# Finer steps in the shared schedule of the fused AdaLN and FFN kernel: the soma branch moved next to its gate with a two-buffer tile, and the Vector, Scalar and GpSimd parts of several steps given places of their own

A Trainium2 kernel in raw Bass, reviewed for correctness before it was run.

## The reference

~~~python
import numpy as np
import jax
import jax.numpy as jnp
def _softmax(x, axis=-1):
    return jax.nn.softmax(x, axis=axis)
def _gelu(x):
    return jax.nn.gelu(x, approximate=True)
def _silu(x):
    return jax.nn.silu(x)
def _sigmoid(x):
    return jax.nn.sigmoid(x)
def _layernorm(x, axis=-1, eps=1e-05):
    m = jnp.mean(x, axis=axis, keepdims=True)
    v = jnp.var(x, axis=axis, keepdims=True)
    return (x - m) / jnp.sqrt(v + eps)
def _scatter_add(tgt, idx, src, axis=0):
    return tgt.at[idx].add(src)
def _segment_sum(src, seg, n):
    return jax.ops.segment_sum(src, seg, n)
kernel_name = 'mk_adaln_ffn_d1_seqx_r8_1b29ed'
def setup_inputs(seed: int=0):
    np.random.seed(seed)
    _w = jnp.asarray
    def _rec_inputs():
        import jax
        import jax.numpy as jnp
        _rk = jax.random.key(seed)
        x = 7.22e-05 + 1 * jax.random.normal(jax.random.fold_in(_rk, 1), (128, 32, 128), jnp.float32)
        _lenS = 32 - jax.random.randint(jax.random.fold_in(_rk, 7), (128,), 0, max(1, 32 // 4) + 1, jnp.int32)
        _lenS2 = 32 - jax.random.randint(jax.random.fold_in(_rk, 8), (128,), 0, max(1, 32 // 4) + 1, jnp.int32)
        condB_tauraws = -5.74692 + 0.777674 * jax.random.normal(jax.random.fold_in(_rk, 11), (128,), jnp.float32)
        cond_256 = -0.000235209 + 0.019331 * jax.random.normal(jax.random.fold_in(_rk, 12), (128, 32), jnp.float32)
        condB_bn2 = jnp.zeros((128,), jnp.float32)
        cond_1024 = -4.10585e-05 + 0.0199478 * jax.random.normal(jax.random.fold_in(_rk, 14), (128, 128), jnp.float32)
        return (x, condB_tauraws, cond_256, condB_bn2, cond_1024)
    x, condB_tauraws, cond_256, condB_bn2, cond_1024 = _rec_inputs()
    def _L0_cond_setup():
        import jax, jax.numpy as jnp
        import numpy as np
        import math
        B, T, E, D = (4, 256, 128, 4)
        def _tau_init(t):
            a = 0.1 ** (1.0 / max(t - 1, 1))
            tt = -math.log(max(a, 1e-10))
            return math.log(math.exp(tt) - 1 + 1e-10)
        def causal_ema(b, tau_raw):
            alpha = jnp.exp(-jax.nn.softplus(tau_raw)).astype(b.dtype)
            def step(h, bt):
                h = alpha * h + bt
                return (h, h)
            h0 = jnp.zeros((b.shape[0], b.shape[2]), b.dtype)
            _, hs = jax.lax.scan(step, h0, jnp.swapaxes(b, 0, 1))
            return jnp.swapaxes(hs, 0, 1)
        key = jax.random.key(seed)
        ks = jax.random.split(key, 10)
        s = 0.02
        return {'x': jax.random.normal(ks[0], (B, T, E), jnp.float32), 'tau_ctx': jnp.float32(_tau_init(max(T // 2, 4))), 'tau_raws': jnp.array([_tau_init(max(T // 2 ** i, 2)) for i in range(D)], jnp.float32), 'Wg': jax.random.normal(ks[1], (E, 2 * E), jnp.float32) * s, 'bg': jnp.full((E,), -0.5, jnp.float32), 'Wn1': jax.random.normal(ks[2], (E // 4, E), jnp.float32) * s, 'bn1': jnp.zeros((E // 4,), jnp.float32), 'Wn2': jax.random.normal(ks[3], (D, E // 4), jnp.float32) * s, 'bn2': jnp.zeros((D,), jnp.float32), 'blend': jax.random.normal(ks[4], (D, E), jnp.float32) * s, 'Wsoma': jax.random.normal(ks[5], (E, E), jnp.float32) * s, 'bsoma': jnp.zeros((E,), jnp.float32), 'Wtemp': jax.random.normal(ks[6], (E, E), jnp.float32) * s, 'btemp': jnp.zeros((E,), jnp.float32), 'Wout': jax.random.normal(ks[7], (E, E), jnp.float32) * s, 'gamma': jnp.ones((E,), jnp.float32), 'beta': jnp.zeros((E,), jnp.float32)}
    _L0_cond_all = _L0_cond_setup()
    _L0_cond_in = {k: v for k, v in _L0_cond_all.items() if k in ('tau_ctx', 'Wg', 'bg', 'Wn1', 'bn1', 'Wsoma', 'bsoma', 'Wtemp', 'btemp', 'Wout', 'gamma', 'beta')}
    del _L0_cond_all
    def _L0_ffn_setup():
        import jax, jax.numpy as jnp
        import numpy as np
        CAPACITY_FACTOR = 0.5
        key = jax.random.key(seed)
        ks = jax.random.split(key, 5)
        B, S, D, F = (4, 512, 128, 512)
        scale_in = 1.0 / np.sqrt(D)
        scale_ff = 1.0 / np.sqrt(F)
        return {'hidden_states': jax.random.normal(ks[0], (B, S, D), dtype=jnp.float32), 'w_router': jax.random.normal(ks[1], (D,), dtype=jnp.float32) * scale_in, 'W1': jax.random.normal(ks[2], (D, F), dtype=jnp.float32) * scale_in, 'b1': jnp.zeros((F,), dtype=jnp.float32), 'W2': jax.random.normal(ks[3], (F, D), dtype=jnp.float32) * scale_ff, 'b2': jnp.zeros((D,), dtype=jnp.float32)}
    _L0_ffn_all = _L0_ffn_setup()
    _L0_ffn_in = {k: v for k, v in _L0_ffn_all.items() if k in ('w_router', 'W1', 'b1', 'W2', 'b2')}
    del _L0_ffn_all
    return {'x': x, 'condB_tauraws': condB_tauraws, 'cond_256': cond_256, 'condB_bn2': condB_bn2, 'cond_1024': cond_1024, 'L0_cond_tau_ctx': _L0_cond_in['tau_ctx'], 'L0_cond_Wg': _L0_cond_in['Wg'], 'L0_cond_bg': _L0_cond_in['bg'], 'L0_cond_Wn1': _L0_cond_in['Wn1'], 'L0_cond_bn1': _L0_cond_in['bn1'], 'L0_cond_Wsoma': _L0_cond_in['Wsoma'], 'L0_cond_bsoma': _L0_cond_in['bsoma'], 'L0_cond_Wtemp': _L0_cond_in['Wtemp'], 'L0_cond_btemp': _L0_cond_in['btemp'], 'L0_cond_Wout': _L0_cond_in['Wout'], 'L0_cond_gamma': _L0_cond_in['gamma'], 'L0_cond_beta': _L0_cond_in['beta'], 'L0_ffn_w_router': _L0_ffn_in['w_router'], 'L0_ffn_W1': _L0_ffn_in['W1'], 'L0_ffn_b1': _L0_ffn_in['b1'], 'L0_ffn_W2': _L0_ffn_in['W2'], 'L0_ffn_b2': _L0_ffn_in['b2']}
def reference(x, condB_tauraws, cond_256, condB_bn2, cond_1024, L0_cond_tau_ctx, L0_cond_Wg, L0_cond_bg, L0_cond_Wn1, L0_cond_bn1, L0_cond_Wsoma, L0_cond_bsoma, L0_cond_Wtemp, L0_cond_btemp, L0_cond_Wout, L0_cond_gamma, L0_cond_beta, L0_ffn_w_router, L0_ffn_W1, L0_ffn_b1, L0_ffn_W2, L0_ffn_b2):
    import jax
    import jax.numpy as jnp
    def _L0_cond_ref(x, tau_ctx, tau_raws, Wg, bg, Wn1, bn1, Wn2, bn2, blend, Wsoma, bsoma, Wtemp, btemp, Wout, gamma, beta):
        import jax, jax.numpy as jnp
        import numpy as np
        import math
        B, T, E, D = (4, 256, 128, 4)
        def _tau_init(t):
            a = 0.1 ** (1.0 / max(t - 1, 1))
            tt = -math.log(max(a, 1e-10))
            return math.log(math.exp(tt) - 1 + 1e-10)
        def causal_ema(b, tau_raw):
            alpha = jnp.exp(-jax.nn.softplus(tau_raw)).astype(b.dtype)
            def step(h, bt):
                h = alpha * h + bt
                return (h, h)
            h0 = jnp.zeros((b.shape[0], b.shape[2]), b.dtype)
            _, hs = jax.lax.scan(step, h0, jnp.swapaxes(b, 0, 1))
            return jnp.swapaxes(hs, 0, 1)
        ctx = causal_ema(x, tau_ctx)
        gate_in = jnp.concatenate([x, ctx], axis=-1)
        wg = jax.nn.sigmoid(jnp.einsum('btc,ec->bte', gate_in, Wg) + bg)
        gated = x * wg
        h1 = jax.nn.gelu(jnp.einsum('btc,hc->bth', x, Wn1) + bn1, approximate=False)
        mod = 0.5 + jax.nn.sigmoid(jnp.einsum('bth,dh->btd', h1, Wn2) + bn2)
        traces = jax.vmap(lambda tau, m: causal_ema(gated * m[..., None], tau))(tau_raws, jnp.moveaxis(mod, -1, 0))
        blend_w = jax.nn.softmax(blend, axis=0)
        temporal = jnp.einsum('dbtc,dc->btc', traces, blend_w)
        gate = jax.nn.sigmoid(jnp.einsum('btc,ec->bte', temporal, Wtemp) + btemp)
        soma = jax.nn.gelu(jnp.einsum('btc,ec->bte', x, Wsoma) + bsoma, approximate=False)
        out = jnp.einsum('btc,ec->bte', soma * gate, Wout)
        mu = out.mean(-1, keepdims=True)
        var = out.var(-1, keepdims=True)
        return (out - mu) / jnp.sqrt(var + 1e-05) * gamma + beta
    def _L0_ffn_ref(hidden_states, w_router, W1, b1, W2, b2):
        import jax, jax.numpy as jnp
        import numpy as np
        CAPACITY_FACTOR = 0.5
        B, S, D = hidden_states.shape
        k = int(S * CAPACITY_FACTOR)
        scores = jnp.einsum('bsd,d->bs', hidden_states, w_router)
        top_scores, top_idx = jax.lax.top_k(scores, k)
        weights = jax.nn.sigmoid(top_scores)
        selected = jnp.take_along_axis(hidden_states, top_idx[:, :, None], axis=1)
        h = jax.nn.gelu(jnp.einsum('bkd,df->bkf', selected, W1) + b1)
        processed = jnp.einsum('bkf,fd->bkd', h, W2) + b2
        update = weights[:, :, None] * processed
        def scatter_one(xb, ib, ub):
            return xb.at[ib].add(ub)
        output = jax.vmap(scatter_one)(hidden_states, top_idx, update)
        return output
    x = x + _L0_ffn_ref(_L0_cond_ref(x, L0_cond_tau_ctx, condB_tauraws, L0_cond_Wg, L0_cond_bg, L0_cond_Wn1, L0_cond_bn1, cond_256, condB_bn2, cond_1024, L0_cond_Wsoma, L0_cond_bsoma, L0_cond_Wtemp, L0_cond_btemp, L0_cond_Wout, L0_cond_gamma, L0_cond_beta), L0_ffn_w_router, L0_ffn_W1, L0_ffn_b1, L0_ffn_W2, L0_ffn_b2)
    return x
_drawn_inputs = setup_inputs
def setup_inputs(seed=0):
    import zlib
    import numpy as np
    out = dict(_drawn_inputs(seed))
    spreads = {'condB_bn2': (0.0, 2.0),
     'L0_cond_bg': (-0.5, 0.6),
     'L0_cond_bn1': (0.0, 2.0),
     'L0_cond_bsoma': (0.0, 0.1),
     'L0_cond_btemp': (0.0, 0.1),
     'L0_cond_gamma': (1.0, 0.2),
     'L0_cond_beta': (0.0, 0.1),
     'L0_ffn_b1': (0.0, 0.398),
     'L0_ffn_b2': (0.0, 0.1)}
    factors = {'condB_tauraws': 8.0, 'cond_256': 200.0, 'cond_1024': 200.0, 'L0_cond_Wn1': 200.0}
    for name, (base, spread) in spreads.items():
        noise = np.random.default_rng([zlib.crc32(name.encode()), seed]).standard_normal(out[name].shape)
        drawn = base * np.exp(spread * noise) if base else spread * noise
        out[name] = jnp.asarray(drawn.astype(out[name].dtype))
    for name, factor in factors.items():
        out[name] = (out[name] * factor).astype(out[name].dtype)
    return out
~~~

## The kernel before

This version passed the check below.

Parts that the change does not touch are left out, as marked.

~~~python
from contextlib import ExitStack
import concourse.bass as bass
from concourse import mybir
P = 128
B, T, E, D, F, HN = 128, 32, 128, 128, 512, 32
TOPK = T // 2
L = T // 2
NCH = T // L
BT = P // T
QT = 4
BQ = BT * QT
QUADS = (1, 2, 2, 2, 1)
BEFORE = tuple(sum(QUADS[:r]) for r in range(len(QUADS) + 1))
R = len(QUADS)
assert BEFORE[R] * BQ == B
NQ = max(QUADS)
NT = NQ * QT
COLS = NT * P
BR = NQ * BQ
SEL = BT * TOPK
NSEL = NT * SEL
NS = NSEL // P
NF = F // P
BANK = 512
SLOT = 2 * BANK
NSLOT = 4
OW = E + 2
NP = 3
ALU = mybir.AluOpType
ACT = mybir.ActivationFunctionType
AX_X = mybir.AxisListType.X
F32 = mybir.dt.float32
F32R = mybir.dt.float32r
BF16 = mybir.dt.bfloat16
REST = 6 * 16
WB = 7 * 16
def tiles(r):
    return QUADS[r] * QT
def per_quad(kind, r):
    return [(kind, r, k) for k in range(QUADS[r])]
def stage_a(r):
    return [("xt", r, 0), ("context", r, 0), ("soma", r, 0), ("h1", r, 0), ("wg", r, 0), ("mod", r, 0)]
def unit(r, *lags):
    return [("unit", r, lag) for lag in lags]
def stage_b(r):
    last = QUADS[r] - 1
    steps = [("split", r, 0), ("nat", r, 0)] + unit(r, 0, 12, 1, 15) + [("state", r, 0)] + unit(r, 2, 13)
    if last:
        steps += [("nat", r, 1)]
    steps += unit(r, 3, 14) + [("carry", r, 0)] + unit(r, 4, 11)
    if last:
        steps += [("state", r, 1)]
    steps += unit(r, 5, 10, 6)
    if last:
        steps += [("carry", r, 1)]
    return steps + unit(r, 9, 7, 8) + [("sum", r, 0)]
def stage_c1(r):
    return ([("gate", r, 0)] + per_quad("out", r) + [("var", r, 0), ("score", r, 0), ("rank", r, 0),
            ("normed", r, 0), ("rank", r, 1), ("pick", r, 0), ("residual", r, 0)])
def stage_c2(r):
    return [("gather", r, 0), ("up", r, 0), ("up", r, 1), ("down", r, 0), ("scatter", r, 0)]
def merged(a, b, start=0.0, end=1.0):
    out, n = [], 0
    for i, step in enumerate(a):
        out.append(step)
        while n < len(b) and start + (end - start) * (n + 0.5) / len(b) <= (i + 1) / len(a):
            out.append(b[n])
            n += 1
    return out + b[n:]
STEPS = ([("turn_a", 0, 0), ("xt", 0, 0), ("decay", 0, 0), ("context", 0, 0), ("soma", 0, 0), ("h1", 0, 0),
          ("turn_b", 0, 0), ("xt", 1, 0), ("alpha", 0, 0), ("wg", 0, 0), ("turn_c", 0, 0), ("mod", 0, 0),
          ("tables", 0, 0), ("context", 1, 0), ("turn_d", 0, 0)]
         + merged(stage_b(0), stage_a(1)[2:] + stage_a(2))
         + merged(stage_b(1), stage_a(3) + stage_a(4) + stage_c1(0), 0.0, 1.0)
         + merged(stage_b(2), stage_c2(0) + stage_c1(1) + stage_c2(1), 0.0, 1.0)
         + merged(stage_b(3), stage_c1(2) + stage_c2(2), 0.1, 1.0)
         + merged(stage_b(4), stage_c1(3) + stage_c2(3), 0.1, 1.0)
         + stage_c1(4) + stage_c2(4))
QUAD = [(r, k) for r in range(R) for k in range(QUADS[r])]
READERS = {"turn_a": 2, "turn_b": 2, "turn_c": 2, "turn_d": 2, "xt": 1, "soma": 1, "h1": 1, "wg": 1, "mod": 1,
           "nat": 2, "state": 1, "carry": 1, "unit": 1, "gate": 1, "out": 1, "gather": 2, "up": 2, "down": 1,
           "scatter": 1}
RING = [(s, i) for s in STEPS if s[0] in READERS for i in range(2 if s[0] == "state" else 1)]
USE = {u: n for n, u in enumerate(RING)}
def filled(step, i=0):
    return USE[step, i] // NSLOT + 1
def reads_before(step, i=0):
    n = USE[step, i]
    return sum(READERS[s[0]] for s, _ in RING[n % NSLOT:n:NSLOT])
def reads_after(step, i=0):
    return reads_before(step, i) + READERS[step[0]]
H1_LAST = {r % 2: r for kind, r, k in STEPS if kind == "mod"}
assert all(STEPS.index(("mod", r, 0)) < STEPS.index(("out", p, 0)) for p, r in H1_LAST.items())
assert max(STEPS.index(("context", r, 0)) for r in range(R)) < STEPS.index(("rank", 0, 0))
def adaln_ffn(nc, x, tau_raws, w_n2, b_n2, blend, tau_ctx, w_g, b_g, w_n1, b_n1, w_soma, b_soma,
              w_temp, b_temp, w_out, gamma, beta, w_router, w_1, b_1, w_2, b_2, out):
    with ExitStack() as ctx:
        def sb(name, shape, dt=F32):
            return ctx.enter_context(nc.sbuf_tensor(name, shape, dt))
        def sem(name):
            return ctx.enter_context(nc.semaphore(name))
        ring = ctx.enter_context(nc.psum_tensor("ring", [P, NSLOT, SLOT], F32))
# ... lines 103 to 135 left out
        tail = sb("tail", [P, D])
        rw = sb("rw", [P, 2])
        rsum = sb("rsum", [P, 2])
        rank_of = sb("rank_of", [P, SEL])
        before = sb("before", [P, T, T], BF16)
        x_nat = sb("x_nat", [P, B // BT, E])
        x_t = sb("x_t", [P, B * T])
        ctx_acc = sb("ctx_acc", [P, B * T])
        gm = sb("gm", [P, 2 * B * T])
        soma = sb("soma", [P, B * T])
        mod_hi, mod_lo = sb("mod_hi", [P, 2, COLS], F32R), sb("mod_lo", [P, 2, COLS], F32R)
        mod_nat = sb("mod_nat", [P, 2, QT, D])
        gated_nat = sb("gated_nat", [P, 2, QT, E])
        state = sb("state", [P, BT, QT, E])
        carried = sb("carried", [P, 2, BR, L])
        prod = sb("prod", [P, NP, SLOT])
        prod_res = sb("prod_res", [P, NT, E])
        o_sb = sb("o_sb", [P, 2, NT, OW])
        stats = sb("stats", [P, NT, 6])
        small = sb("small", [P, 10, NT])
        score = sb("score", [P, T])
        score_b = sb("score_b", [P, T])
        compared = sb("compared", [P, 2, T, T], BF16)
# ... lines 159 to 161 left out
        rank_n = sb("rank_n", [P, T])
        weight = sb("weight", [P, 2, NT])
        pick = sb("pick", [P, NT, SEL])
        pick_t = sb("pick_t", [P, NS, P])
        hid_t = sb("hid_t", [P, NSEL])
        down = sb("down", [P, NS, E])
        h1 = o_sb[0:HN].rearrange("p i n w -> p i (n w)")[:, :, 0:COLS]
        decayed = state[:, :, :, :].rearrange("p b n e -> p (b n) e")
        x_in = [sem(f"x_in{r}") for r in range(R)]
        wa_in, ba_in, tau_in, wb_in, rest_in = (sem(n) for n in ("wa_in", "ba_in", "tau_in", "wb_in", "rest_in"))
# ... lines 172 to 195 left out
        def slot(step, i=0):
            return ring[:, USE[step, i] % NSLOT, :]
        def cols_of(step):
            return slot(step)[:, 0:tiles(step[1]) * P]
        def full(step, i=0):
            return slot_full[USE[step, i] % NSLOT]
        def read(step, i=0):
            return slot_read[USE[step, i] % NSLOT]
        def tiles_of(buf, r):
            return buf[:, BEFORE[r] * QT:BEFORE[r + 1] * QT]
        def part(buf, r, first=0, last=None):
            last = tiles(r) * P if last is None else last
            return buf[:, BEFORE[r] * BANK + first:BEFORE[r] * BANK + last]
        def gated(r):
            return gm[:, 2 * BEFORE[r] * BANK:][:, 0:QUADS[r] * BANK]
        def sig(r):
# ... lines 212 to 221 left out
        LAGS = [k for kind, r, k in STEPS if kind == "unit" and r == 0]
# ... lines 223 to 227 left out
        def _(sp):
# ... lines 229 to 245 left out
            for r in range(R):
                step = ("scatter", r, 0)
                sp.wait_ge(read(step), reads_after(step))
                sp.dma_start(tiles_of(y_dram, r), tiles_of(x_nat, r)).then_inc(y_out, 16)
            sp.wait_ge(y_out, R * 16)
        @block.gpsimd
        def _(pool):
            nc.gpsimd.memset(ident[:, :], 0.0).then_inc(own_pool, 1)
            nc.gpsimd.memset(ones[:, :], 1.0).then_inc(own_pool, 1)
            pool.wait_ge(own_pool, 2)
            nc.gpsimd.affine_select(out=ident[:, :], in_=ident[:, :], compare_op=ALU.not_equal, fill=1.0,
                                    base=0, pattern=[[-1, P]], channel_multiplier=1).then_inc(consts, 1)
            nc.gpsimd.memset(before[:, :, :], 1.0).then_inc(own_pool, 1)
            nc.gpsimd.iota(rank_of[:, :], pattern=[[0, BT], [1, TOPK]], base=0, channel_multiplier=0,
                           allow_small_or_imprecise_dtypes=True).then_inc(own_pool, 1)
            pool.wait_ge(own_pool, 4)
            places = rank_of[:, :].rearrange("p (b j) -> p b j", b=BT)
            nc.gpsimd.affine_select(out=places, in_=places, compare_op=ALU.is_ge, fill=-1.0, base=0,
                                    pattern=[[-T, BT], [0, TOPK]], channel_multiplier=1).then_inc(own_pool, 1)
            pool.wait_ge(own_pool, 5)
            nc.gpsimd.affine_select(out=places, in_=places, compare_op=ALU.is_ge, fill=-1.0, base=T - 1,
                                    pattern=[[T, BT], [0, TOPK]], channel_multiplier=-1).then_inc(consts, 1)
            nc.gpsimd.affine_select(out=before[:, :, :], in_=before[:, :, :], compare_op=ALU.is_ge, fill=0.0,
                                    base=-1, pattern=[[1, T], [-1, T]], channel_multiplier=0).then_inc(consts, 1)
            pool.wait_ge(rest_in, REST)
            for step in STEPS:
                kind, r, k = step
                if kind == "xt":
                    pool.wait_ge(read(step), reads_after(step))
                    x_r = tiles_of(x_nat, r)
                    nc.gpsimd.tensor_tensor(x_r, x_r, beta_r[:, None, :].to_broadcast([P, tiles(r), E]),
                                            ALU.add).then_inc(xb_done, 1)
                elif kind == "unit" and k > 0:
                    i = LAGS.index(k)
                    n = r * (L - 1) + i - 1
                    dst = lagged(part(ctx_acc, r), r, k, shift=1)
                    pool.wait_ge(read(step), reads_after(step))
                    if i > 1:
                        pool.wait_ge(acc_done, sums_to(r, i - 1))
                    nc.gpsimd.tensor_tensor(dst, dst, in_slot(prod[:, n % NP, :], r, k), ALU.add).then_inc(acc_done, 1)
                elif kind == "sum":
                    for q in range(QUADS[r]):
                        pool.wait_ge(read(("carry", r, q)), reads_after(("carry", r, q)))
                    pool.wait_ge(acc_done, sums_to(r, L - 1))
                    dst = part(ctx_acc, r).rearrange("p (b t) -> p b t", t=T)[:, :, L:]
                    nc.gpsimd.tensor_tensor(dst, dst, carried[:, r % 2, 0:QUADS[r] * BQ], ALU.add).then_inc(acc_done, 1)
                elif kind == "residual":
                    pool.wait_ge(norm_done, BEFORE[r + 1] * QT)
                    if r:
                        pool.wait_ge(res_done, r)
                    nc.gpsimd.tensor_tensor(prod_res[:, 0:tiles(r), :], o_sb[:, r % 2, 0:tiles(r), 0:E],
                                            gamma_r[:, None, :].to_broadcast([P, tiles(r), E]),
                                            ALU.mult).then_inc(own_pool, 1)
                    pool.wait_ge(own_pool, 6 + r)
                    pool.wait_ge(xb_done, r + 1)
                    nc.gpsimd.tensor_tensor(tiles_of(x_nat, r), tiles_of(x_nat, r), prod_res[:, 0:tiles(r), :],
                                            ALU.add).then_inc(res_done, 1)
        @block.scalar
        def _(act):
            act.dma_start(wg_in[:, :], w_g).then_inc(wa_in, 16)
            act.dma_start(taus[:, 0:1], col(tau_raws)).then_inc(tau_in, 16)
            act.dma_start(wsoma_in[:, :], w_soma).then_inc(wa_in, 16)
            act.dma_start(bsoma[:, :], col(b_soma)).then_inc(ba_in, 16)
            act.dma_start(bn1[:, :], col(b_n1)).then_inc(ba_in, 16)
            for dst, src in ((blend_in[:, :], blend), (wtemp_in[:, :], w_temp), (wout_in[:, :], w_out),
                             (btemp[:, :], col(b_temp)), (gamma_c[:, :], col(gamma)), (beta_c[:, :], col(beta)),
                             (router[:, :], col(w_router))):
                act.dma_start(dst, src).then_inc(wb_in, 16)
            for step in STEPS:
                kind, r, k = step
                if kind in ("xt", "soma", "h1", "wg", "mod", "nat", "carry", "gate", "out", "gather", "up"):
                    act.wait_ge(full(step), filled(step))
                if kind == "decay":
                    act.wait_ge(tau_in, 2 * 16)
                    nc.scalar.activation(tau_e[:, :], taus[:, :], ACT.Exp).then_inc(exped, 1)
                    act.wait_ge(ba_in, 4 * 16)
                elif kind == "turn_b":
                    act.wait_ge(alphas_done, 2)
                    nc.scalar.activation(sexp[:, :], blend_t[:, :], ACT.Exp, bias=smax[:, :],
                                         accum_out=ssum[:, :]).then_inc(exped, 1)
                elif kind == "turn_d":
                    act.wait_ge(wb_in, WB)
                elif kind == "xt":
                    nc.scalar.activation(part(x_t, r), cols_of(step), ACT.Copy).then_inc(read(step), 1)
                elif kind == "soma":
                    nc.scalar.activation(part(soma, r), cols_of(step), ACT.Gelu,
                                         bias=bsoma[:, :]).then_inc(read(step), 1)
                elif kind == "h1":
                    if r >= 2:
                        last = ("mod", r - 2, 0)
                        act.wait_ge(full(last), filled(last))
                    nc.scalar.activation(h1[:, r % 2, 0:tiles(r) * P], cols_of(step)[0:HN], ACT.Gelu,
                                         bias=bn1[:, :]).then_inc(read(step), 1)
                elif kind == "wg":
                    nc.scalar.activation(gated(r), cols_of(step), ACT.Sigmoid, bias=bg[:, :]).then_inc(read(step), 1)
                elif kind == "mod":
                    nc.scalar.activation(sig(r), cols_of(step), ACT.Sigmoid, bias=bn2[:, :]).then_inc(read(step), 1)
                elif kind == "split":
                    act.wait_ge(read(("mod", r, 0)), reads_after(("mod", r, 0)))
                    if r >= 2:
                        last = ("unit", r - 2, LAGS[-1])
                        act.wait_ge(full(last), filled(last))
                    nc.scalar.activation(mod_hi[:, r % 2, 0:tiles(r) * P], sig(r), ACT.Copy,
                                         bias=0.5).then_inc(hi_done, 1)
                elif kind == "nat":
                    q = BEFORE[r] + k
                    if q >= 2:
                        last = ("state", *QUAD[q - 2])
                        act.wait_ge(full(last, 1), filled(last, 1))
                    nc.scalar.activation(gated_nat[:, q % 2, :, :].rearrange("p n e -> p (n e)"),
                                         slot(step)[:, BANK:], ACT.Copy).then_inc(read(step), 1)
                elif kind == "carry":
                    if r >= 2 and k == 0:
                        act.wait_ge(acc_done, sums_to(r - 1, 0))
                    dst = carried[:, r % 2, k * BQ:(k + 1) * BQ, :].rearrange("p b t -> p (b t)")
                    nc.scalar.activation(dst, slot(step)[:, 0:BQ * L], ACT.Copy).then_inc(read(step), 1)
                elif kind == "gate":
                    nc.scalar.activation(part(x_t, r), cols_of(step), ACT.Sigmoid,
                                         bias=btemp[:, :]).then_inc(read(step), 1)
                elif kind == "out":
                    if r < 2 and k == 0:
                        last = ("mod", H1_LAST[r], 0)
                        act.wait_ge(full(last), filled(last))
                    elif k == 0:
                        last = ("gather", r - 2, 0)
                        act.wait_ge(res_done, r - 1)
                        act.wait_ge(full(last), filled(last))
                    src = slot(step).rearrange("p (h n) -> p h n", h=2)[:, :, 0:2 * OW]
                    dst = o_sb[:, r % 2, k * QT:(k + 1) * QT, :].rearrange("p (h n) w -> p h (n w)", h=2)
                    nc.scalar.activation(dst, src, ACT.Copy).then_inc(read(step), 1)
                elif kind == "var":
                    nc.scalar.activation(warm[:, :], ones[:, 0:1], ACT.Sqrt)
                    act.wait_ge(var_done, r + 1)
                    nc.scalar.activation(small[:, 6, 0:tiles(r)], small[:, 5, 0:tiles(r)], ACT.Sqrt).then_inc(std_done, 1)
                elif kind == "normed":
                    act.wait_ge(score_done, r + 1)
                    for n in range(tiles(r)):
                        nc.scalar.activation(o_sb[:, r % 2, n, 0:E], o_sb[:, r % 2, n, 0:E], ACT.Identity,
                                             bias=small[:, 8, n:n + 1],
                                             scale=small[:, 7, n:n + 1]).then_inc(norm_done, 1)
                    nc.scalar.activation(small[:, 9, 0:tiles(r)], score[:, 0:tiles(r)], ACT.Tanh,
                                         scale=0.5).then_inc(sig_done, 1)
                elif kind == "gather":
# ... lines 389 to 393 left out
                elif kind == "up":
                    if r == 0 and k == 0:
                        act.wait_ge(rest_in, REST)
                    n_sel = tiles(r) * SEL
                    for i in range(2):
# ... lines 399 to 403 left out
        def _(dve):
            own = [0]
            def settled():
                own[0] += 1
                return own[0]
            nc.vector.memset(powers[:, 0:1], 1.0)
            nc.vector.memset(score[:, :], 0.0)
            nc.vector.memset(tail_row[:, :, :], 1.0).then_inc(own_dve, 1)
            dve.wait_ge(own_dve, settled())
            for step in STEPS:
                kind, r, k = step
                if kind in ("turn_a", "turn_b", "turn_c", "turn_d", "nat", "unit", "down", "scatter"):
                    dve.wait_ge(full(step), filled(step))
                if kind == "turn_a":
                    nc.vector.tensor_copy(turned_w[:, :], slot(step)[:, 0:3 * P + HN]).then_inc(read(step), 1)
                    nc.vector.tensor_copy(wn2_t[:, :], slot(step)[0:HN, BANK:BANK + P]).then_inc(read(step), 1)
                elif kind == "decay":
# ... lines 421 to 424 left out
                    dve.wait_ge(own_dve, settled())
                    nc.vector.tensor_copy(ctx_decay, alpha_ctx.to_broadcast([P, COLS])).then_inc(own_dve, 1)
                    dve.wait_ge(own_dve, settled())
                    nc.vector.memset(ctx_decay.rearrange("p (b t) -> p b t", t=T)[:, :, 0:1],
# ... lines 429 to 452 left out
                elif kind == "turn_c":
                    nc.vector.tensor_copy(blend_w[:, :], slot(step)[:, 0:P]).then_inc(read(step), 1)
                    nc.vector.tensor_copy(tail[:, :], slot(step)[:, P:2 * P]).then_inc(read(step), 1)
                elif kind == "tables":
                    turned = ("turn_c", 0, 0)
                    dve.wait_ge(read(turned), reads_after(turned))
                    nc.vector.tensor_tensor(decayed, blend_w[:, None, :].to_broadcast([P, L, E]),
                                            powers[:, 0:L, None].to_broadcast([P, L, E]),
# ... lines 461 to 464 left out
                    nc.vector.tensor_tensor(decayed_lo[:, :, :], decayed, decayed_hi[:, :, :].bitcast(F32),
                                            ALU.subtract).then_inc(tabled, 1)
                elif kind == "turn_d":
                    nc.vector.tensor_copy(wout_t[:, E:E + 2], slot(step)[:, 0:2]).then_inc(read(step), 1)
                    nc.vector.tensor_copy(rsum[:, :], slot(step)[:, 2:4]).then_inc(read(step), 1)
                elif kind == "context":
                    dve.wait_ge(alphas_done, 1)
                    dve.wait_ge(read(("xt", r, 0)), reads_after(("xt", r, 0)))
                    nc.vector.tensor_tensor_scan(part(ctx_acc, r), ctx_decay[:, 0:tiles(r) * P], part(x_t, r), 0.0, ALU.mult,
                                                 ALU.add).then_inc(ctx_done, 1)
                elif kind == "wg":
                    dve.wait_ge(read(step), reads_after(step))
                    nc.vector.tensor_tensor(gated(r), gated(r), part(x_t, r),
                                            ALU.mult).then_inc(gated_done, 1)
                elif kind == "split":
                    dve.wait_ge(read(("mod", r, 0)), reads_after(("mod", r, 0)))
                    if r >= 2:
                        last = ("unit", r - 2, LAGS[-1])
                        dve.wait_ge(full(last), filled(last))
                    dve.wait_ge(hi_done, r + 1)
                    nc.vector.scalar_tensor_tensor(
                        out=mod_lo[:, r % 2, 0:tiles(r) * P], in0=sig(r), scalar=0.5,
                        in1=mod_hi[:, r % 2, 0:tiles(r) * P].bitcast(F32), op0=ALU.add, op1=ALU.subtract).then_inc(split_done, 1)
                elif kind == "nat":
                    q = BEFORE[r] + k
                    if q >= 2:
                        last = ("state", *QUAD[q - 2])
                        dve.wait_ge(full(last, 1), filled(last, 1))
                    nc.vector.scalar_tensor_tensor(
                        out=mod_nat[:, q % 2], in0=slot(step)[:, 0:BANK].rearrange("p (n d) -> p n d", n=QT),
                        scalar=0.5, in1=tail[:, None, :].to_broadcast([P, QT, D]), op0=ALU.add,
                        op1=ALU.mult).then_inc(read(step), 1)
                elif kind == "state":
                    q = BEFORE[r] + k
                    if q:
                        last = ("carry", *QUAD[q - 1])
                        dve.wait_ge(full(last), filled(last))
                    for i in range(2):
                        dve.wait_ge(full(step, i), filled(step, i))
                        nc.vector.tensor_tensor(
                            state[:, 2 * i:2 * i + 2].rearrange("p b n e -> p (b n) e"),
                            slot(step, i).rearrange("p (n e) -> p n e", e=E),
                            blend_w[:, None, :].to_broadcast([P, 2 * QT, E]), ALU.mult).then_inc(read(step, i), 1)
                elif kind == "unit":
                    dve.wait_ge(gated_done, r + 1)
                    if k:
                        n = r * (L - 1) + LAGS.index(k) - 1
                        if n >= NP:
                            m = n - NP
                            dve.wait_ge(acc_done, sums_to(m // (L - 1), m % (L - 1) + 1))
                        dst = in_slot(prod[:, n % NP, :], r, k)
                    else:
                        dst = lagged(part(ctx_acc, r), r, 0)
                    nc.vector.tensor_tensor(dst, in_slot(slot(step), r, k), lagged(gated(r), r, k),
                                            ALU.mult).then_inc(read(step), 1)
                elif kind == "gate":
                    dve.wait_ge(read(step), reads_after(step))
                    nc.vector.tensor_tensor(part(x_t, r), part(x_t, r), part(soma, r),
                                            ALU.mult).then_inc(sg_done, 1)
                elif kind == "out":
                    dve.wait_ge(read(step), reads_after(step))
                    for n in range(k * QT, (k + 1) * QT):
                        last = nc.vector.bn_stats(stats[:, n, :], o_sb[:, r % 2, n, 0:E])
                    last.then_inc(own_dve, 1)
                    dve.wait_ge(own_dve, settled())
                elif kind == "var":
                    s = [small[:, i, 0:tiles(r)] for i in range(10)]
                    m_e, v_e, m_o, v_o = (stats[:, 0:tiles(r), i] for i in (1, 2, 4, 5))
                    nc.vector.tensor_tensor(s[0], m_e, m_o, ALU.add)
                    nc.vector.tensor_tensor(s[3], v_e, v_o, ALU.add)
# ... lines 535 to 541 left out
                    nc.vector.tensor_scalar(s[5], s[4], 1.0 / E, 1e-5, ALU.mult, ALU.add).then_inc(var_done, 1)
                elif kind == "score":
                    dve.wait_ge(std_done, r + 1)
                    s = [small[:, i, 0:tiles(r)] for i in range(10)]
                    nc.vector.reciprocal(s[7], s[6]).then_inc(own_dve, 1)
                    dve.wait_ge(own_dve, settled())
                    nc.vector.scalar_tensor_tensor(out=s[8], in0=s[0], scalar=-0.5, in1=s[7],
                                                   op0=ALU.mult, op1=ALU.mult)
                    nc.vector.tensor_tensor(s[3], o_sb[:, r % 2, 0:tiles(r), E], s[7], ALU.mult).then_inc(own_dve, 1)
                    dve.wait_ge(own_dve, settled())
                    nc.vector.scalar_tensor_tensor(out=s[4], in0=s[8], scalar=rsum[:, 0:1], in1=s[3],
                                                   op0=ALU.mult, op1=ALU.add).then_inc(own_dve, 1)
                    dve.wait_ge(own_dve, settled())
                    nc.vector.tensor_scalar(score[:, 0:tiles(r)], s[4], rsum[:, 1:2], None,
                                            ALU.add).then_inc(score_done, 1)
                elif kind == "rank" and k == 0:
                    dve.wait_ge(score_done, r + 1)
                    nc.vector.transpose(score_b[:, :], score[:, :]).then_inc(own_dve, 1)
                    dve.wait_ge(own_dve, settled())
                    other = score_b[:, None, :].to_broadcast([P, T, T])
                    this = score_b[:, :, None].to_broadcast([P, T, T])
                    nc.vector.tensor_tensor(gt[:, :, :], other, this, ALU.is_gt)
                    nc.vector.tensor_tensor(eq[:, :, :], other, this, ALU.is_equal).then_inc(own_dve, 1)
                    dve.wait_ge(own_dve, settled())
                elif kind == "rank":
                    dve.wait_ge(consts, 3)
                    nc.vector.tensor_tensor(eq[:, :, :], eq[:, :, :], before[:, :, :],
                                            ALU.mult).then_inc(own_dve, 1)
                    dve.wait_ge(own_dve, settled())
                    nc.vector.tensor_tensor(gt[:, :, :], gt[:, :, :], eq[:, :, :], ALU.add).then_inc(own_dve, 1)
                    dve.wait_ge(own_dve, settled())
                    nc.vector.tensor_reduce(rank_b[:, :], gt[:, :, :], AX_X, ALU.add).then_inc(own_dve, 1)
                    dve.wait_ge(own_dve, settled())
                    nc.vector.transpose(rank_n[:, :], rank_b[:, :]).then_inc(own_dve, 1)
                    dve.wait_ge(own_dve, settled())
                elif kind == "pick":
                    n = tiles(r)
                    if r:
                        last = ("gather", r - 1, 0)
                        dve.wait_ge(full(last), filled(last))
                    nc.vector.tensor_tensor(pick[:, 0:n, :], rank_of[:, None, :].to_broadcast([P, n, SEL]),
                                            rank_n[:, 0:n, None].to_broadcast([P, n, SEL]),
                                            ALU.is_equal).then_inc(pick_done, 1)
                    dve.wait_ge(sig_done, r + 1)
                    nc.vector.tensor_scalar(weight[:, r % 2, 0:n], small[:, 9, 0:n], 0.5, 0.5, ALU.mult,
                                            ALU.add).then_inc(own_dve, 1)
                    dve.wait_ge(own_dve, settled())
                    nc.vector.scalar_tensor_tensor(out=weight[:, r % 2, 0:n], in0=rank_n[:, 0:n], scalar=float(TOPK),
                                                   in1=weight[:, r % 2, 0:n], op0=ALU.is_lt,
                                                   op1=ALU.mult).then_inc(own_dve, 1)
                    dve.wait_ge(own_dve, settled())
                elif kind == "down":
                    dve.wait_ge(rest_in, REST)
# ... lines 595 to 598 left out
                elif kind == "scatter":
                    dve.wait_ge(res_done, r + 1)
                    for n in range(tiles(r)):
                        res = x_nat[:, BEFORE[r] * QT + n, :]
                        src = slot(step)[:, n % 2 * BANK + n // 2 * E:][:, 0:E]
                        last = nc.vector.scalar_tensor_tensor(
                            out=res, in0=src, scalar=weight[:, r % 2, n:n + 1], in1=res, op0=ALU.mult,
                            op1=ALU.add)
                    last.then_inc(read(step), 1)
        @block.tensor
        def _(pe):
            for step in STEPS:
                kind, r, k = step
                if kind not in READERS:
                    continue
                for i in range(2 if kind == "state" else 1):
                    if reads_before(step, i):
                        pe.wait_ge(read(step, i), reads_before(step, i))
                dst = slot(step)
                banks = [slice(i * BANK, (i + 1) * BANK) for i in range(QUADS[r])]
                if kind == "turn_a":
                    pe.wait_ge(wa_in, 4 * 16)
                    pe.wait_ge(consts, 1)
# ... lines 622 to 643 left out
                elif kind in ("soma", "h1"):
                    pe.wait_ge(read(("turn_a", 0, 0)), reads_after(("turn_a", 0, 0)))
                    pe.wait_ge(read(("xt", r, 0)), reads_after(("xt", r, 0)))
                    w, rows = (wsoma_t, P) if kind == "soma" else (wn1_t, HN)
                    for half in banks:
# ... lines 649 to 654 left out
                elif kind == "mod":
                    pe.wait_ge(read(("h1", r, 0)), reads_after(("h1", r, 0)))
                    for half in banks:
                        last = nc.tensor.matmul(dst[:, half], wn2_t[:, :], h1[:, r % 2, half], start=True, stop=True)
                elif kind == "nat":
                    pe.wait_ge(gated_done, r + 1)
                    pe.wait_ge(read(("mod", r, 0)), reads_after(("mod", r, 0)))
                    for i, src in enumerate((sig(r), gated(r))):
                        for n in range(QT):
# ... lines 664 to 666 left out
                elif kind == "state":
                    q = BEFORE[r] + k
                    pe.wait_ge(read(("nat", r, k)), reads_after(("nat", r, k)))
                    for n in range(QT):
                        for b in range(BT):
# ... lines 672 to 675 left out
                            if n == QT - 1 and b % 2:
                                last.then_inc(full(step, b // 2), 1)
                    continue
                elif kind == "carry":
                    for i in range(2):
                        pe.wait_ge(read(("state", r, k), i), reads_after(("state", r, k), i))
                    for n in range(QT):
                        for b in range(BT):
# ... lines 684 to 701 left out
                elif kind == "out":
                    pe.wait_ge(sg_done, r + 1)
                    for n in range(QT):
                        at = n // 2 * BANK + n % 2 * OW
# ... lines 706 to 716 left out
                elif kind == "up":
                    pe.wait_ge(read(("gather", r, 0)), reads_after(("gather", r, 0)))
                    pe.wait_ge(rest_in, REST)
                    n_sel = tiles(r) * SEL
# ... lines 721 to 725 left out
                elif kind == "down":
                    for i in range(2):
                        pe.wait_ge(read(("up", r, i)), reads_after(("up", r, i)))
                    for n in range(tiles(r) // 2):
                        for f in range(NF):
# ... lines 731 to 734 left out
                elif kind == "scatter":
                    pe.wait_ge(read(("down", r, 0)), reads_after(("down", r, 0)))
                    for n in range(tiles(r)):
                        rows = slice(n % 2 * SEL, (n % 2 + 1) * SEL)
                        last = nc.tensor.matmul(dst[:, n % 2 * BANK + n // 2 * E:][:, 0:E],
                                                pick_t[rows, n // 2, :], down[rows, n // 2, :],
                                                start=True, stop=True)
                last.then_inc(full(step), 1)
_INS = ["x", "condB_tauraws", "cond_256", "condB_bn2", "cond_1024", "L0_cond_tau_ctx", "L0_cond_Wg",
        "L0_cond_bg", "L0_cond_Wn1", "L0_cond_bn1", "L0_cond_Wsoma", "L0_cond_bsoma", "L0_cond_Wtemp",
        "L0_cond_btemp", "L0_cond_Wout", "L0_cond_gamma", "L0_cond_beta", "L0_ffn_w_router", "L0_ffn_W1",
        "L0_ffn_b1", "L0_ffn_W2", "L0_ffn_b2"]
def kernel(**inputs):
# ... lines 748 to 753 left out
    for name in _INS:
# ... lines 755 to 758 left out
        args.append(nc.dram_tensor(f"in_{name}_dram", a.shape, _mybir.dt.from_np(a.dtype), kind="ExternalInput").ap())
    args.append(nc.dram_tensor("out_0_dram", (B, T, E), _mybir.dt.from_np(_np.dtype("float32")),
# ... lines 761 to 765 left out
~~~

## The change

All compute engines walk one static list, `STEPS`. The change splits several steps so that each engine's share has its own position: the gating product, the low half of the modulation, the beta addition, the statistics, the square root and the routing weights. The soma projection moves from the input stage to just before the gate that uses it, so the full-length `soma` tile shrinks to two alternating buffers of `COLS` columns. The beta addition on GpSimd now starts as soon as the transposes have read `x_nat`. The arithmetic stays the same; engines should wait less on work placed too early in their queues.

~~~diff
--- before.py
+++ after.py
@@ -38,14 +38,14 @@
     return QUADS[r] * QT
 def per_quad(kind, r):
     return [(kind, r, k) for k in range(QUADS[r])]
 def stage_a(r):
-    return [("xt", r, 0), ("context", r, 0), ("soma", r, 0), ("h1", r, 0), ("wg", r, 0), ("mod", r, 0)]
+    return [(kind, r, 0) for kind in ("xt", "context", "plus_beta", "h1", "wg", "mod", "gated")]
 def unit(r, *lags):
     return [("unit", r, lag) for lag in lags]
 def stage_b(r):
     last = QUADS[r] - 1
-    steps = [("split", r, 0), ("nat", r, 0)] + unit(r, 0, 12, 1, 15) + [("state", r, 0)] + unit(r, 2, 13)
+    steps = [("split", r, 0), ("nat", r, 0), ("low", r, 0)] + unit(r, 0, 12, 1, 15) + [("state", r, 0)] + unit(r, 2, 13)
     if last:
         steps += [("nat", r, 1)]
     steps += unit(r, 3, 14) + [("carry", r, 0)] + unit(r, 4, 11)
     if last:
@@ -54,10 +54,11 @@
     if last:
         steps += [("carry", r, 1)]
     return steps + unit(r, 9, 7, 8) + [("sum", r, 0)]
 def stage_c1(r):
-    return ([("gate", r, 0)] + per_quad("out", r) + [("var", r, 0), ("score", r, 0), ("rank", r, 0),
-            ("normed", r, 0), ("rank", r, 1), ("pick", r, 0), ("residual", r, 0)])
+    return ([("soma", r, 0), ("gate", r, 0), ("soma_gate", r, 0)] + per_quad("out", r) + per_quad("stats", r)
+            + [(kind, r, 0) for kind in ("var", "std", "score", "normed", "rank", "tie", "pick", "weight",
+                                         "residual")])
 def stage_c2(r):
     return [("gather", r, 0), ("up", r, 0), ("up", r, 1), ("down", r, 0), ("scatter", r, 0)]
 def merged(a, b, start=0.0, end=1.0):
     out, n = [], 0
@@ -66,11 +67,11 @@
         while n < len(b) and start + (end - start) * (n + 0.5) / len(b) <= (i + 1) / len(a):
             out.append(b[n])
             n += 1
     return out + b[n:]
-STEPS = ([("turn_a", 0, 0), ("xt", 0, 0), ("decay", 0, 0), ("context", 0, 0), ("soma", 0, 0), ("h1", 0, 0),
+STEPS = ([("turn_a", 0, 0), ("xt", 0, 0), ("decay", 0, 0), ("context", 0, 0), ("h1", 0, 0),
           ("turn_b", 0, 0), ("xt", 1, 0), ("alpha", 0, 0), ("wg", 0, 0), ("turn_c", 0, 0), ("mod", 0, 0),
-          ("tables", 0, 0), ("context", 1, 0), ("turn_d", 0, 0)]
+          ("tables", 0, 0), ("gated", 0, 0), ("context", 1, 0), ("turn_d", 0, 0), ("plus_beta", 0, 0)]
          + merged(stage_b(0), stage_a(1)[2:] + stage_a(2))
          + merged(stage_b(1), stage_a(3) + stage_a(4) + stage_c1(0), 0.0, 1.0)
          + merged(stage_b(2), stage_c2(0) + stage_c1(1) + stage_c2(1), 0.0, 1.0)
          + merged(stage_b(3), stage_c1(2) + stage_c2(2), 0.1, 1.0)
@@ -141,9 +142,9 @@
         x_nat = sb("x_nat", [P, B // BT, E])
         x_t = sb("x_t", [P, B * T])
         ctx_acc = sb("ctx_acc", [P, B * T])
         gm = sb("gm", [P, 2 * B * T])
-        soma = sb("soma", [P, B * T])
+        soma = sb("soma", [P, 2, COLS])
         mod_hi, mod_lo = sb("mod_hi", [P, 2, COLS], F32R), sb("mod_lo", [P, 2, COLS], F32R)
         mod_nat = sb("mod_nat", [P, 2, QT, D])
         gated_nat = sb("gated_nat", [P, 2, QT, E])
         state = sb("state", [P, BT, QT, E])
@@ -269,10 +270,11 @@
                                     base=-1, pattern=[[1, T], [-1, T]], channel_multiplier=0).then_inc(consts, 1)
             pool.wait_ge(rest_in, REST)
             for step in STEPS:
                 kind, r, k = step
-                if kind == "xt":
-                    pool.wait_ge(read(step), reads_after(step))
+                if kind == "plus_beta":
+                    turned = ("xt", r, 0)
+                    pool.wait_ge(full(turned), filled(turned))
                     x_r = tiles_of(x_nat, r)
                     nc.gpsimd.tensor_tensor(x_r, x_r, beta_r[:, None, :].to_broadcast([P, tiles(r), E]),
                                             ALU.add).then_inc(xb_done, 1)
                 elif kind == "unit" and k > 0:
@@ -327,9 +329,11 @@
                     act.wait_ge(wb_in, WB)
                 elif kind == "xt":
                     nc.scalar.activation(part(x_t, r), cols_of(step), ACT.Copy).then_inc(read(step), 1)
                 elif kind == "soma":
-                    nc.scalar.activation(part(soma, r), cols_of(step), ACT.Gelu,
+                    if r >= 2:
+                        act.wait_ge(sg_done, r - 1)
+                    nc.scalar.activation(soma[:, r % 2, 0:tiles(r) * P], cols_of(step), ACT.Gelu,
                                          bias=bsoma[:, :]).then_inc(read(step), 1)
                 elif kind == "h1":
                     if r >= 2:
                         last = ("mod", r - 2, 0)
@@ -359,8 +363,10 @@
                         act.wait_ge(acc_done, sums_to(r - 1, 0))
                     dst = carried[:, r % 2, k * BQ:(k + 1) * BQ, :].rearrange("p b t -> p (b t)")
                     nc.scalar.activation(dst, slot(step)[:, 0:BQ * L], ACT.Copy).then_inc(read(step), 1)
                 elif kind == "gate":
+                    last = ("soma", r, 0)
+                    act.wait_ge(full(last), filled(last))
                     nc.scalar.activation(part(x_t, r), cols_of(step), ACT.Sigmoid,
                                          bias=btemp[:, :]).then_inc(read(step), 1)
                 elif kind == "out":
                     if r < 2 and k == 0:
@@ -372,9 +378,9 @@
                         act.wait_ge(full(last), filled(last))
                     src = slot(step).rearrange("p (h n) -> p h n", h=2)[:, :, 0:2 * OW]
                     dst = o_sb[:, r % 2, k * QT:(k + 1) * QT, :].rearrange("p (h n) w -> p h (n w)", h=2)
                     nc.scalar.activation(dst, src, ACT.Copy).then_inc(read(step), 1)
-                elif kind == "var":
+                elif kind == "std":
                     nc.scalar.activation(warm[:, :], ones[:, 0:1], ACT.Sqrt)
                     act.wait_ge(var_done, r + 1)
                     nc.scalar.activation(small[:, 6, 0:tiles(r)], small[:, 5, 0:tiles(r)], ACT.Sqrt).then_inc(std_done, 1)
                 elif kind == "normed":
@@ -471,13 +477,13 @@
                     dve.wait_ge(alphas_done, 1)
                     dve.wait_ge(read(("xt", r, 0)), reads_after(("xt", r, 0)))
                     nc.vector.tensor_tensor_scan(part(ctx_acc, r), ctx_decay[:, 0:tiles(r) * P], part(x_t, r), 0.0, ALU.mult,
                                                  ALU.add).then_inc(ctx_done, 1)
-                elif kind == "wg":
-                    dve.wait_ge(read(step), reads_after(step))
+                elif kind == "gated":
+                    dve.wait_ge(read(("wg", r, 0)), reads_after(("wg", r, 0)))
                     nc.vector.tensor_tensor(gated(r), gated(r), part(x_t, r),
                                             ALU.mult).then_inc(gated_done, 1)
-                elif kind == "split":
+                elif kind == "low":
                     dve.wait_ge(read(("mod", r, 0)), reads_after(("mod", r, 0)))
                     if r >= 2:
                         last = ("unit", r - 2, LAGS[-1])
                         dve.wait_ge(full(last), filled(last))
@@ -516,14 +522,15 @@
                     else:
                         dst = lagged(part(ctx_acc, r), r, 0)
                     nc.vector.tensor_tensor(dst, in_slot(slot(step), r, k), lagged(gated(r), r, k),
                                             ALU.mult).then_inc(read(step), 1)
-                elif kind == "gate":
-                    dve.wait_ge(read(step), reads_after(step))
-                    nc.vector.tensor_tensor(part(x_t, r), part(x_t, r), part(soma, r),
+                elif kind == "soma_gate":
+                    for last in (("soma", r, 0), ("gate", r, 0)):
+                        dve.wait_ge(read(last), reads_after(last))
+                    nc.vector.tensor_tensor(part(x_t, r), part(x_t, r), soma[:, r % 2, 0:tiles(r) * P],
                                             ALU.mult).then_inc(sg_done, 1)
-                elif kind == "out":
-                    dve.wait_ge(read(step), reads_after(step))
+                elif kind == "stats":
+                    dve.wait_ge(read(("out", r, k)), reads_after(("out", r, k)))
                     for n in range(k * QT, (k + 1) * QT):
                         last = nc.vector.bn_stats(stats[:, n, :], o_sb[:, r % 2, n, 0:E])
                     last.then_inc(own_dve, 1)
                     dve.wait_ge(own_dve, settled())
@@ -553,18 +560,18 @@
                                                    op0=ALU.mult, op1=ALU.add).then_inc(own_dve, 1)
                     dve.wait_ge(own_dve, settled())
                     nc.vector.tensor_scalar(score[:, 0:tiles(r)], s[4], rsum[:, 1:2], None,
                                             ALU.add).then_inc(score_done, 1)
-                elif kind == "rank" and k == 0:
+                elif kind == "rank":
                     dve.wait_ge(score_done, r + 1)
                     nc.vector.transpose(score_b[:, :], score[:, :]).then_inc(own_dve, 1)
                     dve.wait_ge(own_dve, settled())
                     other = score_b[:, None, :].to_broadcast([P, T, T])
                     this = score_b[:, :, None].to_broadcast([P, T, T])
                     nc.vector.tensor_tensor(gt[:, :, :], other, this, ALU.is_gt)
                     nc.vector.tensor_tensor(eq[:, :, :], other, this, ALU.is_equal).then_inc(own_dve, 1)
                     dve.wait_ge(own_dve, settled())
-                elif kind == "rank":
+                elif kind == "tie":
                     dve.wait_ge(consts, 3)
                     nc.vector.tensor_tensor(eq[:, :, :], eq[:, :, :], before[:, :, :],
                                             ALU.mult).then_inc(own_dve, 1)
                     dve.wait_ge(own_dve, settled())
@@ -581,8 +588,10 @@
                         dve.wait_ge(full(last), filled(last))
                     nc.vector.tensor_tensor(pick[:, 0:n, :], rank_of[:, None, :].to_broadcast([P, n, SEL]),
                                             rank_n[:, 0:n, None].to_broadcast([P, n, SEL]),
                                             ALU.is_equal).then_inc(pick_done, 1)
+                elif kind == "weight":
+                    n = tiles(r)
                     dve.wait_ge(sig_done, r + 1)
                     nc.vector.tensor_scalar(weight[:, r % 2, 0:n], small[:, 9, 0:n], 0.5, 0.5, ALU.mult,
                                             ALU.add).then_inc(own_dve, 1)
                     dve.wait_ge(own_dve, settled())
~~~

## The check

The check is the build for the chip, then a run in the instruction-level simulator with its race detector on. The run must end, and the outputs must be finite and agree with the reference within bounds. The ways it can end:

A. it passes
B. a data race: two accesses to the same memory (SBUF, PSUM or DRAM) that nothing orders, a PSUM bank conflict among them
C. a semaphore race: a wait that different increments can meet, or an increment or clear that is not ordered with a wait and can change what the wait sees
D. deadlock or hang: instructions wait on each other for ever, whether the build finds the cycle, the simulator stops, or the run times out
E. NaN or inf turns up in an output or on the way
F. wrong values: finite, but they differ from the reference by more than the check allows
G. a read of memory that was never written or still holds another tile's data, or an access out of bounds
H. the build refuses the kernel: no space, an operand or instruction that the hardware rules do not allow, or a check of the builder such as low-precision accumulation
I. the chip stops the program with an error

## The review, before the run

The main risk is a dependency that the old placement supplied for free. Each moved piece is traced below, using only the shown lines; several alias and PE lines are left out of the listing.

**`x_t`, the riskiest buffer.** The soma matmul now reads `part(x_t, r)` late, and the gate overwrites the same columns.
- ScalarE writes the sigmoid only after `act.wait_ge(full(last), filled(last))` with `last = ("soma", r, 0)`, so the PE read is finished.
- The h1 and wg reads ended before ScalarE evacuated those slots.
- The VectorE reads (`context`, `gated`) precede `unit` through `gated_done`. `unit` feeds the GpSimd sums, on which the gate's input `ctx_acc` depends.
- `soma_gate` waits for both slot reads, and PE `out` waits `sg_done, r + 1`.

**`soma[:, r % 2, ...]`.** Round r reuses the buffer of r-2. `act.wait_ge(sg_done, r - 1)` needs r-1 products, which are rounds 0 to r-2. For r = 2, 3, 4 the values are 1, 2, 3, all exact. The widest round has 8 tiles, or 1024 columns, equal to `COLS`.

**`x_nat` and beta.** GpSimd now waits for `full(("xt", r, 0))` instead of ScalarE's read. The hazard is the PE transposes reading `x_nat`, and `full` rides on the last of them. The same idiom already protects `h1`. The slice `stage_a(1)[2:]` still drops exactly `xt` and `context`, and it keeps `plus_beta`. Rounds 0 to 4 each appear once and in order, so `xb_done >= r + 1` at the residual is exact. `beta_r` is covered by `rest_in`.

**`gated`.** It waits `read(("wg", r, 0))`, which also proves that PE has finished with the context in `ctx_acc` before `unit` 0 overwrites it. `nat` and `unit` still wait `gated_done, r + 1`, and every `gated` r precedes `stage_b(r)`.

**`low`.** It follows `nat` but precedes the first `unit`. It still waits for `mod`, for `hi_done` and, from r = 2, for the last unit of r-2. The VectorE part of `nat` has its own `full` wait and its own reuse wait on `state`, so it borrowed nothing from the old split.

**Ring accounting.** The new names are absent from `READERS`, so they take no slot and PE skips them. The prologue becomes turn_a 0, xt0 1, h1 2, turn_b 3, xt1 4, wg 5, turn_c 6, mod 7, turn_d 8. For example, turn_d on slot 0 waits for 2 + 1 = 3 reads, which turn_a and xt1 supply. `USE` recomputes the rest. PE cannot refill a slot before all its reads, so a later use cannot satisfy an earlier count.

**Deadlock.** Each new wait names an earlier step or an earlier engine of the same step: `std` after `var`, `score` after `std`, `normed` after `score`, `weight` after `normed`, `out` after `soma_gate`. Every compute engine walks the same order, so no cycle forms.

**Small tiles.** `weight` r waits `sig_done`, so ScalarE has read `score` and `small` 7 and 8 before the next round's `score` writes them. The next tanh into `small` 9 waits for the next `score_done`, after `weight` r. `rank_n` is settled in `tie` before `pick` and `weight`. `stats` reads `o_sb` after `read(("out", r, k))`, and `normed` rewrites it after `score_done`. The `own_dve` count follows emission order, and the GpSimd value `6 + r` is unchanged.

**Aliases.** `h1` lies in `o_sb`; mods 3 and 4 still precede `out` 1 and `out` 0, as the assertion demands. All `context` steps precede `rank` 0.

**Values and space.** Formulas, masks and accumulation groups are unchanged. `soma` falls from 16 KiB to 8 KiB per partition, and reads stay within written columns.

The least trusted place is the late overwrite of `x_t` after the moved soma matmul, because part of its ordering runs through hidden PE lines. The explicit `full` wait closes the new hazard.

Chances: A 0.90, B 0.04, C 0.01, D 0.02, E 0.003, F 0.01, G 0.005, H 0.01, I 0.002.

Forecast: A

## The result

The version passed the check.

## Which parts matter

Each of these was run through the same check:

- the change without its part at lines 145 to 331 (from `soma = sb("soma", [P, B * T])`) of the kernel before: was refused by the build ("IndexError: too many indices for AP: access pattern is 2-dimensional, but 3 were indexed /   line 768, in kernel: adaln_ffn(nc, *args) /   line 406, in adaln_ffn: @block.vector")
- the change without its part at lines 363 to 376 (from `nc.scalar.activation(part(x_t, r), cols_of(step), ACT.Sigmoid,`) of the kernel before: passed the check
- the change without its part at lines 475 to 525 (from `elif kind == "wg":`) of the kernel before: was refused by the build ("IndexError: slice (Some(0), Some(512), None) for dimension 1 is out of range [0, 2] for [128, 2, 1024] /   line 770, in kernel: adaln_ffn(nc, *args) /   line 409, in adaln_ffn: @block.vector")

## Why

The version passed. The evidence beyond that pass is thin: of three runs with a part left out, two stopped at the build and one passed. The ordering below is therefore mostly read from the code.

**`x_t` between the moved soma matmul and the gate.** PE's soma matmul now reads `part(x_t, r)` late, and ScalarE's gate writes the same columns. The change adds a wait on `full(("soma", r, 0))` to ScalarE's gate branch.

The run without that part, which also restores `"var"` as ScalarE's square-root step, still passed. So the wait is not what keeps this safe. The reason is visible: `"soma"` is in the list of kinds at the head of ScalarE's loop. ScalarE therefore executes `act.wait_ge(full(step), filled(step))` at its own soma step, and `stage_c1` puts that step before `("gate", r, 0)`. The added wait asks for the same semaphore and the same count again on the same engine. It would begin to matter if `("soma", r, 0)` were placed after the gate in the list. The added wait would then be the only order of the two at the gate (not run).

**The square root.** In that same run, ScalarE did the square root at `("var", r, 0)` instead of `("std", r, 0)`. It waits `var_done` in either place and VectorE's score waits `std_done`, so the position affects only when ScalarE stalls.

**`soma[:, r % 2, ...]`.** Round r overwrites the buffer of round r-2. `act.wait_ge(sg_done, r - 1)` asks for counts 1, 2 and 3 in rounds 2, 3 and 4, which covers the product of round r-2 each time.

A second chain covers the same hazard. PE's `out` waits `sg_done, r + 1`, ScalarE's `out` waits for that fill, and ScalarE reaches `out` of round r-2 before `soma` of round r. By the code, dropping the `sg_done` wait should also be harmless (not run).

**The two refused builds.** Leaving out the first part kept `soma` two-dimensional while VectorE indexed it with three indices. Leaving out the third kept VectorE's old `part(soma, r)` on the new `[128, 2, 1024]` tile. They show that the tile shape and its users must change together. They say nothing of waits.

**`x_nat`.** The transposes read it and GpSimd then adds beta in place. `pool.wait_ge(full(turned), filled(turned))` orders the two, because the increment rides on `last`, the step's last PE instruction (the transposes' own lines are left out). Without it, GpSimd could write while PE reads (not run). The residual still waits `xb_done, r + 1`.

**`gated` and `low`.** Their waits travelled with them: `read(("wg", r, 0))` for the first; `mod`, `hi_done` and the last unit of r-2 for the second. Consumers are gated by semaphore counts, not by list position: `nat` and `unit` wait `gated_done, r + 1`. `low` still precedes the first `unit` in the list. Had it followed a unit that needs `mod_lo`, VectorE could have waited on that unit before producing its input (not run, and PE's unit lines are left out).

**The ring.** New kinds are absent from `READERS`, so PE skips them and no slot is taken. `USE` is rebuilt from the new list. In the prologue `turn_d` is use 8, slot 0, and waits for 2 + 1 = 3 reads, from `turn_a` and `xt` of round 1.

No run isolates the `sg_done` wait, the beta wait, or the moves of `gated` and `low`.

## On a chip

The TensorE page states that matmuls complete in program order, and the orders through `full(...)` lean on that in silicon. The ScalarE page gives activation tables finite error budgets; the kernel ranks scores by exact comparison in `rank`, so a near tie could be picked differently on a chip. Whether the simulator reproduces those tables is not shown.

## The review in hindsight

The forecast of A was right. It rested on tracing the moved branches to their own waits and, against deadlock, on showing that each new wait names an earlier step or an earlier engine of the same step.

There is one omission. The review wrote that "The explicit `full` wait closes the new hazard" and rested the order of soma against gate on it. The wait does order the two, but the run without that part passed as well. The review did not ask what ScalarE had already waited for: `"soma"` is in the loop-head list, and that step precedes `gate`, so the wait repeats one already met.

The `sg_done` counts 1, 2, 3 were correct. The second chain to the same order, through PE's and ScalarE's `out`, went unnoticed.

"part of its ordering runs through hidden PE lines" was a fair caution. For soma against gate the final `last.then_inc(full(step), 1)` is visible, though the soma matmul lines themselves are left out.

## What to carry to other kernels

When a step is moved within a shared schedule, list the waits that each engine has already executed before the new position, then judge which new waits add anything. A wait that looks like the guard of a reused buffer may repeat an earlier one. To tell the two apart, look for an earlier wait on the same engine for the same semaphore and count, or for a second chain that covers the same hazard; a run that passes without the wait, as one did here, supports that reading but does not prove it. When a tile changes from full length to alternating buffers, change its allocation and all its users together; here both partial versions were refused by the build.
